# Deferring the squares, their running sum and the conv-output stores by one round in the depthwise-conv phase

A Trainium2 kernel in Tile, reviewed for correctness before it was run.

## The reference

~~~python
import numpy as np
import jax
import jax.numpy as jnp
def _softmax(x, axis=-1):
    return jax.nn.softmax(x, axis=axis)
def _gelu(x):
    return jax.nn.gelu(x, approximate=True)
def _silu(x):
    return jax.nn.silu(x)
def _sigmoid(x):
    return jax.nn.sigmoid(x)
def _layernorm(x, axis=-1, eps=1e-5):
    m = jnp.mean(x, axis=axis, keepdims=True)
    v = jnp.var(x, axis=axis, keepdims=True)
    return (x - m) / jnp.sqrt(v + eps)
def _scatter_add(tgt, idx, src, axis=0):
    return tgt.at[idx].add(src)
def _segment_sum(src, seg, n):
    return jax.ops.segment_sum(src, seg, n)
kernel_name = 'mk_conv_seq_d2_conv_nchw384_93e2cc'
def setup_inputs(seed: int = 0):
    np.random.seed(seed)
    _w = jnp.asarray
    def _rec_inputs():
        import jax
        import jax.numpy as jnp
        _gk = jax.random.key(seed)
        x = 7.572e-06 + 1 * jax.random.normal(jax.random.fold_in(_gk, 1), (32, 384, 28, 28), jnp.float32)
        return x
    x = _rec_inputs()
    def _L0_conv_setup():
        import jax, jax.numpy as jnp
        import numpy as np
        C = 384
        H = 4 * C
        EPS_LN = 1e-06
        EPS_GRN = 1e-06
        key = jax.random.key(seed)
        ks = jax.random.split(key, 8)
        x = jax.random.normal(ks[0], (32, C, 28, 28), dtype=jnp.float32)
        dw_w = jax.random.normal(ks[1], (C, 1, 7, 7), dtype=jnp.float32) * 0.02
        dw_b = jnp.zeros((C,), dtype=jnp.float32)
        ln_g = jnp.ones((C,), dtype=jnp.float32)
        ln_b = jnp.zeros((C,), dtype=jnp.float32)
        w1 = jax.random.normal(ks[2], (C, H), dtype=jnp.float32) * 0.02
        b1 = jnp.zeros((H,), dtype=jnp.float32)
        grn_g = jnp.zeros((H,), dtype=jnp.float32)
        grn_b = jnp.zeros((H,), dtype=jnp.float32)
        w2 = jax.random.normal(ks[3], (H, C), dtype=jnp.float32) * 0.02
        b2 = jnp.zeros((C,), dtype=jnp.float32)
        return {'x': x, 'dw_w': dw_w, 'dw_b': dw_b, 'ln_g': ln_g, 'ln_b': ln_b, 'w1': w1, 'b1': b1, 'grn_g': grn_g, 'grn_b': grn_b, 'w2': w2, 'b2': b2}
    _L0_conv_all = _L0_conv_setup()
    _L0_conv_in = {k: v for k, v in _L0_conv_all.items() if k in ('dw_w', 'dw_b', 'ln_g', 'ln_b', 'w1', 'b1', 'grn_g', 'grn_b', 'w2', 'b2', )}
    del _L0_conv_all
    def _L1_conv_setup():
        import jax, jax.numpy as jnp
        import numpy as np
        B, C, H, W_SP = (32, 384, 64, 64)
        R = 8
        STD = 0.02
        key = jax.random.key(seed)
        ks = jax.random.split(key, 6)
        return {'x': jax.random.normal(ks[0], (B, C, H, W_SP), dtype=jnp.float32), 'W1': jax.random.normal(ks[1], (R, C), dtype=jnp.float32) * STD, 'W2_1': jax.random.normal(ks[2], (R, C // R), dtype=jnp.float32) * STD, 'W2_2': jax.random.normal(ks[3], (R,), dtype=jnp.float32) * STD, 'W3': jax.random.normal(ks[4], (R, C), dtype=jnp.float32) * STD, 'Wfc': jax.random.normal(ks[5], (C, 3 * R), dtype=jnp.float32) * STD}
    _L1_conv_all = _L1_conv_setup()
    _L1_conv_in = {k: v for k, v in _L1_conv_all.items() if k in ('W1', 'W2_1', 'W2_2', 'W3', 'Wfc', )}
    del _L1_conv_all
    return {
        "x": x,
        "L0_conv_dw_w": _L0_conv_in["dw_w"],
        "L0_conv_dw_b": _L0_conv_in["dw_b"],
        "L0_conv_ln_g": _L0_conv_in["ln_g"],
        "L0_conv_ln_b": _L0_conv_in["ln_b"],
        "L0_conv_w1": _L0_conv_in["w1"],
        "L0_conv_b1": _L0_conv_in["b1"],
        "L0_conv_grn_g": _L0_conv_in["grn_g"],
        "L0_conv_grn_b": _L0_conv_in["grn_b"],
        "L0_conv_w2": _L0_conv_in["w2"],
        "L0_conv_b2": _L0_conv_in["b2"],
        "L1_conv_W1": _L1_conv_in["W1"],
        "L1_conv_W2_1": _L1_conv_in["W2_1"],
        "L1_conv_W2_2": _L1_conv_in["W2_2"],
        "L1_conv_W3": _L1_conv_in["W3"],
        "L1_conv_Wfc": _L1_conv_in["Wfc"],
    }
def reference(x, L0_conv_dw_w, L0_conv_dw_b, L0_conv_ln_g, L0_conv_ln_b, L0_conv_w1, L0_conv_b1, L0_conv_grn_g, L0_conv_grn_b, L0_conv_w2, L0_conv_b2, L1_conv_W1, L1_conv_W2_1, L1_conv_W2_2, L1_conv_W3, L1_conv_Wfc):
    import jax
    import jax.numpy as jnp
    def _L0_conv_ref(x, dw_w, dw_b, ln_g, ln_b, w1, b1, grn_g, grn_b, w2, b2):
        import jax, jax.numpy as jnp
        import numpy as np
        C = 384
        H = 4 * C
        EPS_LN = 1e-06
        EPS_GRN = 1e-06
        residual = x
        y = jax.lax.conv_general_dilated(x, dw_w, window_strides=(1, 1), padding=[(3, 3), (3, 3)], dimension_numbers=('NCHW', 'OIHW', 'NCHW'), feature_group_count=C)
        y = y + dw_b[None, :, None, None]
        y = jnp.transpose(y, (0, 2, 3, 1))
        mu = jnp.mean(y, axis=-1, keepdims=True)
        var = jnp.mean(jnp.square(y - mu), axis=-1, keepdims=True)
        y = (y - mu) * jax.lax.rsqrt(var + EPS_LN) * ln_g + ln_b
        y = jnp.einsum('bhwc,cf->bhwf', y, w1) + b1
        y = jax.nn.gelu(y, approximate=False)
        gx = jnp.sqrt(jnp.sum(jnp.square(y), axis=(1, 2), keepdims=True))
        nx = gx / (jnp.mean(gx, axis=-1, keepdims=True) + EPS_GRN)
        y = grn_g * (y * nx) + grn_b + y
        y = jnp.einsum('bhwf,fc->bhwc', y, w2) + b2
        y = jnp.transpose(y, (0, 3, 1, 2))
        return residual + y
    def _L1_conv_ref(x, W1, W2_1, W2_2, W3, Wfc):
        import jax, jax.numpy as jnp
        import numpy as np
        B, C, H, W_SP = (32, 384, 64, 64)
        R = 8
        STD = 0.02
        b, c, h, w = x.shape
        r = W1.shape[0]
        avg = jnp.mean(x, axis=(2, 3))
        mx = jnp.max(x, axis=(2, 3))
        mn = jnp.min(x, axis=(2, 3))
        avg_out = avg @ W1.T
        max_out = jnp.einsum('brg,rg->br', mx.reshape(b, r, c // r), W2_1) * W2_2
        min_out = mn @ W3.T
        combined = jnp.concatenate([avg_out, max_out, min_out], axis=1)
        logits = combined @ Wfc.T
        return jax.nn.sigmoid(logits[:, :, None, None] + x)
    def _gn(v, G=32, eps=1e-5):
        B_, C_, H_, W_ = v.shape
        g = v.reshape(B_, G, C_ // G, H_, W_)
        m = jnp.mean(g, axis=(2, 3, 4), keepdims=True)
        s = jnp.var(g, axis=(2, 3, 4), keepdims=True)
        return ((g - m) / jnp.sqrt(s + eps)).reshape(v.shape)
    def _ln_c(v, eps=1e-6):
        m = jnp.mean(v, axis=1, keepdims=True)
        s = jnp.var(v, axis=1, keepdims=True)
        return (v - m) / jnp.sqrt(s + eps)
    def _ln_t(v, eps=1e-5):
        m = jnp.mean(v, axis=-1, keepdims=True)
        s = jnp.var(v, axis=-1, keepdims=True)
        return (v - m) / jnp.sqrt(s + eps)
    def _to_tokens(v):
        B_, C_, H_, W_ = v.shape
        return v.reshape(B_, C_, H_ * W_).transpose(0, 2, 1)
    def _from_tokens(t, like):
        B_, C_, H_, W_ = like.shape
        return t.transpose(0, 2, 1).reshape(B_, C_, H_, W_)
    x = _L0_conv_ref(x, L0_conv_dw_w, L0_conv_dw_b, L0_conv_ln_g, L0_conv_ln_b, L0_conv_w1, L0_conv_b1, L0_conv_grn_g, L0_conv_grn_b, L0_conv_w2, L0_conv_b2)
    x = _L1_conv_ref(x, L1_conv_W1, L1_conv_W2_1, L1_conv_W2_2, L1_conv_W3, L1_conv_Wfc)
    return x
~~~

## The kernel before

This version passed the check below.

Parts that the change does not touch are left out, as marked.

~~~python
from contextlib import ExitStack
from itertools import product
import concourse.bass as bass
import concourse.tile as tile
from concourse import mybir
from concourse.masks import make_identity
from concourse._compat import with_exitstack
F32 = mybir.dt.float32
AF = mybir.ActivationFunctionType
ALU = mybir.AluOpType
AX = mybir.AxisListType
P = 128
C = 384
CB = C // P
FF = 4 * C
FB = FF // P
HW = 28
NT = HW * HW
NH = NT // 2
RH = HW // 2
R = 8
EPS = 1e-6
NQD = 4
RQ = HW // NQD
PW = 32
YR = RQ * HW
YP = RQ * PW
S0 = HW - 4
FL = 8 * PW
TC = 2 * NQD
NK = C // TC
NWARM = 54
ROWS_IN = (0, 1, 2, 3, -1, 4, -2, 5, -3, 6)
FORMS = (
# ... lines 35 to 45 left out
UPSTEPS = (
# ... lines 47 to 62 left out
FIRST_UP = (
# ... lines 64 to 79 left out
NS = len(UPSTEPS)
PLACE = {step[0]: i for i, step in enumerate(UPSTEPS)}
KT = FB // 3
SUMS = (
# ... lines 84 to 123 left out
STEPS = (
# ... lines 125 to 163 left out
UPPARTS = (("A", 0, "+20-21"), ("B", 3, "+10-11"), ("C", 3, "+00+9B"))
PARTS = (
# ... lines 166 to 176 left out
SCALED = (1, 3, 2, 0)
ND = len(STEPS)
KD = FB // 4
NQ4 = NT // 4
SLOTS = 15
UD = 2
TURNED = 10
UG = 5
# ... lines 185 to 203 left out
):
    nc = tc.nc
    B = x.shape[0]
    const = ctx.enter_context(tc.tile_pool(name="const", bufs=1))
    dram = ctx.enter_context(tc.tile_pool(name="dram", bufs=1, space=bass.MemoryType.DRAM))
    smp = ctx.enter_context(tc.tile_pool(name="smp", bufs=3))
    fs = [dram.tile([P + 1, FL], F32, name=f"fs_{cb}") for cb in range(CB)]
    yd = dram.tile([P, C, YP], F32, name="yd")
    rsd = dram.tile([P, YR], F32, name="rsd")
    u1d = dram.tile([KT, P, NS, P], F32, name="u1d")
    u2d = dram.tile([ND // UD, P, UD * KD * P], F32, name="u2d")
    ident = const.tile([P, P], F32, name="ident")
    make_identity(nc, ident)
    NV = 5 * CB + 3 * FB
    vecs = const.tile([P, NV], F32, name="vecs")
    dwb_t, lng_t, lnb_t, b2_t, w21_t = (vecs[:, i * CB : (i + 1) * CB] for i in range(5))
    b1_t, gg_t, gb_t = (vecs[:, 5 * CB + i * FB : 5 * CB + (i + 1) * FB] for i in range(3))
    b1f = const.tile([P, FB], F32, name="b1f")
    ones_f = const.tile([P, P], F32, name="ones_f")
    nc.gpsimd.memset(ones_f, 1.0)
    NQ = 3 * CB
    gate = const.tile([P, NQ, R], F32, name="gate")
    fct = const.tile([P, CB, NQ, R], F32, name="fct")
    stats = const.tile([P, NQD * YR + 2 * YP], F32, name="stats")
    ssum = stats[:, : NQD * YR]
    acc = stats[:, NQD * YR :]
    dws = const.tile([P, 1], F32, name="dws")
    nc.gpsimd.memset(stats, 0.0)
    eps_t = const.tile([P, 1], F32, name="eps_t")
    nc.gpsimd.memset(eps_t, EPS)
    yip = ctx.enter_context(tc.tile_pool(name="yip", bufs=1))
    yis = {}
    ws = const.tile([P, CB * FF], F32, name="ws")
    NU1 = 6
    u1_tiles = []
    def load_u1(t, i, pin=False):
# ... lines 240 to 242 left out
        if pin:
            tc.keep_in_program_order(ins)
        u1_tiles.append(w)
        return w
    first_u1 = {}
    NA = len(FORMS) - 1
    room = const.tile([P, CB * NT + NA * NH], F32, name="room")
# ... lines 250 to 254 left out
    EARLY_G = (0, 1)
    def load_y(b):
        yi = yis[b] = yip.tile([P, CB, NQD, YP], F32, tag="yi", name=f"yi_{b}")
# ... lines 258 to 264 left out
    def load_rb(b):
        if b == 0:
            rb = d_room[:, : NQD * YR].rearrange("p (q n) -> p q n", n=YR)
        else:
            rb = rbp.tile([P, NQD, YR], F32, tag="rb", name=f"rb_{b}")
        rbs[b] = rb
        ins = nc.sync.dma_start(
            rb,
            bass.AP(
                tensor=rsd.tensor,
                offset=rsd.offset + b * YR,
                ap=[[0, P], [B * YR, NQD], [1, YR]],
            ),
        )
        if b <= 1:
            tc.keep_in_program_order(ins)
    def load_y_part(b, yi, cb, p0, p1):
        return nc.sync.dma_start(
            yi[p0:p1, cb],
            yd.rearrange("(q b) c n -> b c q n", b=B)[b, cb * P + p0 : cb * P + p1],
        )
    def rows(v):
# ... lines 287 to 289 left out
    def normed(b, cbs=range(CB)):
        if b not in accs:
            accs[b] = (
                xp.tile([P, CB, NT], F32, tag="x", name=f"acc_{b}") if b == 1 else room_acc
# ... lines 294 to 308 left out
    def forms_up(b, names=None, eng=nc.gpsimd):
        if b not in feats:
            acc = accs.pop(b)
            o = feats[b] = {
                f"{k}{'ab'[h]}": acc[:, k, h * NH : (h + 1) * NH]
# ... lines 314 to 337 left out
    with ExitStack() as one:
        tp = one.enter_context(tc.tile_pool(name="tp", bufs=1))
        ufp = one.enter_context(tc.tile_pool(name="ufp", bufs=6))
        ycp = one.enter_context(tc.tile_pool(name="ycp", bufs=3))
        yep = one.enter_context(tc.tile_pool(name="yep", bufs=2))
        sqp = one.enter_context(tc.tile_pool(name="sqp", bufs=2))
        pscs = [
            one.enter_context(tc.tile_pool(name=f"psc{i}", bufs=4, space=bass.MemoryType.PSUM))
# ... lines 346 to 348 left out
        def bank1(name, other=0):
            return pscs[(n_now + other) % 2].tile([P, 512], F32, tag="pc", name=name)
        scr = yip.tile([P, CB, NQD, YP], F32, tag="yi", name="scr")
# ... lines 352 to 368 left out
        NN = RQ * B
        XR, TR = 2, 4
        XW = XR * 2 * NT + PW - HW
        xis = [
            room[:, CB * NT : CB * NT + XW] if n == 0 else tp.tile([P, XW], F32, name=f"xi_{n}")
            for n in range(NXI)
        ]
        xts = [tp.tile([P, HW, PW], F32, name=f"xt_{n}") for n in range(NXT)]
        tmat = [tp.tile([P, PW + TR * 2 * FL], F32, name=f"tmat_{n}") for n in range(NT2)]
        lr = tp.tile([P, CB, 2], F32, name="lr")
        mcol = tp.tile([P, FB], F32, name="mcol")
        dwb = tp.tile([P, C], F32, name="dwb")
# ... lines 381 to 389 left out
        def load_x(m, rounds=None):
            r0, r1 = rounds or (0, XR)
            for q in (0, 2, 1, 3) if m < NXI else range(NQD):
                eng = nc.scalar if m < NXI and q >= 2 else nc.sync
                base = x[:1, TC * (XR * m + r0) + 2 * q, :]
                keep(
                    eng.dma_start(
# ... lines 397 to 400 left out
                        bass.AP(
                            tensor=base.tensor,
                            offset=base.offset,
                            ap=[[C * NT, B], [TC * NT, r1 - r0], [1, 2 * NT]],
                        ),
                    )
                )
        def load_t(m, rounds=None, qs=(0, 2, 1, 3)):
            r0, r1 = rounds or (0, TR)
            cb, r = divmod((m * TR + r0) * TC, P)
            for q in qs:
                keep(
                    nc.sync.dma_start(
# ... lines 414 to 416 left out
                        bass.AP(
                            tensor=fs[cb].tensor,
                            offset=fs[cb].offset + (r + 2 * q) * FL,
                            ap=[[1, PW], [TC * FL, r1 - r0], [1, 2 * FL]],
                        ),
                    )
# ... lines 423 to 465 left out
                keep(nc.tensor.matmul(warmth[:, :P], ones_f, ones_f, start=True, stop=True))
        turn_x(0)
        load_t(0, (1, TR))
        for i in range(XR):
            load_x(1, (i, i + 1))
        turn_x(1)
        w1r = ws.rearrange("p (k f) -> p k f", f=FF)
        w1v = ws.rearrange("p (k t m c) -> p t k m c", t=KT, m=3, c=P)
        w2v = ws.rearrange("p (t k m c) -> p t k m c", t=KD, k=4, c=P)
        U1, U2, U2E = 15, 28, NK - 3
        stores = []
        SG = 24
        def kept(op):
            return lambda *args, **kw: keep(op(*args, **kw))
        def gate_weights(ends):
            kept(nc.vector.tensor_scalar)(gate[:, :CB, :], awt[:, 0], 1.0 / NT, None, ALU.mult)
            kept(nc.vector.tensor_copy)(gate[:, 2 * CB :, :], awt[:, 1])
            for cb in range(CB):
                kept(nc.vector.tensor_scalar)(
                    grp[:, cb, :], w22b, w21_t[:, cb : cb + 1], None, ALU.mult
                )
            G = C // R
            kept(nc.gpsimd.affine_select)(
                out=grp_a, in_=grp, pattern=[[P, CB], [-G, R]], compare_op=ALU.is_ge,
                fill=0.0, base=0, channel_multiplier=1,
            )
            kept(nc.gpsimd.affine_select)(
                out=gate[:, CB : 2 * CB, :], in_=grp_a, pattern=[[-P, CB], [G, R]],
                compare_op=ALU.is_ge, fill=0.0, base=G - 1, channel_multiplier=-1,
            )
            for cb in range(CB):
                kept(nc.vector.tensor_copy)(
                    fct[:, cb].rearrange("p (v q) r -> p v q r", v=3),
                    ends[cb][:, : 3 * R]
                    .rearrange("p (v r) -> p v r", v=3)
                    .unsqueeze(2)
                    .to_broadcast([P, 3, CB, R]),
                )
        pair = {}
        shared = {}
        held = tp.tile([P, 4, KD * P], F32, name="held")
        homes = {
            **{("u1", k): room[:, (i + 1) * KT * P : (i + 2) * KT * P] for i, k in enumerate("ABC")},
            **{("u2", k): room[:, i * KD * P : (i + 1) * KD * P] for i, k in enumerate("CGBDEJ")},
            **{("u2", k): held[:, i] for i, k in enumerate("AHFI")},
        }
        def blocks(which, wv, text):
            todo = sorted(terms(text), key=lambda x: (-x[0], x[1] == 9))
            return [
                (sg, shared[which, k] if m == 9 else wv[:, :, int(k), m, :]) for sg, m, k in todo
            ]
        def summed(t, blks):
            if len(blks) > 1 and blks[0][0] > 0:
                (_, a), (sg, c) = blks[:2]
                keep(nc.gpsimd.tensor_tensor(t, a, c, ALU.add if sg > 0 else ALU.subtract))
                blks = blks[2:]
            else:
                keep(nc.scalar.activation(t, blks[0][1], AF.Identity, scale=float(blks[0][0])))
                blks = blks[1:]
            for sg, blk in blks:
                keep(nc.gpsimd.tensor_tensor(t, t, blk, ALU.add if sg > 0 else ALU.subtract))
        def part_w(which, wv, name, text):
            t = homes[which, name].rearrange("p (t c) -> p t c", c=P)
            summed(t, blocks(which, wv, text))
            shared[which, name] = t
        def form_w(name, wv, text, to, dst=()):
            if not dst or dst[0] == 0:
                pair["t"] = ufp.tile([P, UD * KD, P], F32, tag="uf", name=name)
            n = wv.shape[1]
            at = dst[0] * n if dst else 0
            t = pair["t"][:, at : at + n, :]
            summed(t, blocks(name[:2], wv, text))
            if not dst:
                stores.append((n_now + 2, to, t))
            elif dst[0] == UD - 1:
                stores.append((n_now + (3 if n_now < NK - 6 else 2), to, pair["t"]))
        def end_product(dst, w, v):
            keep(
                nc.tensor.matmul(dst, w, v, start=False, stop=True, skip_group_check=True)
            )
        NC, FC = 10, 3
        def center_sums(g, pb):
            for n in range(g * FC, (g + 1) * FC):
                for cb in range(CB):
                    end_product(
                        pb[:, 2 * n : 2 * n + 2], w1r[:, cb, n * P : (n + 1) * P], lr[:, cb]
                    )
        means = room[:, : 4 * P]
        def center_means(g):
            pm = bank1(f"pm_{g}", 1)
            for i in range(4):
                f = 4 * g + i
                keep(
                    nc.tensor.matmul(
                        pm[:, i * P : (i + 1) * P], mcol[:, f : f + 1].to_broadcast([P, P]),
                        ident, start=True, stop=True,
                    )
                )
            keep(nc.scalar.activation(means, pm, AF.Identity))
        def center_w(g):
            for cb in range(CB):
                w = w1r[:, cb, 4 * g * P : 4 * (g + 1) * P]
                keep(
                    nc.vector.scalar_tensor_tensor(
                        w, w, lng_t[:, cb : cb + 1], means, ALU.mult, ALU.add
                    )
                )
        def raw1(cb):
            load(
                ws.rearrange("p (cb f) -> p cb f", f=FF)[:, cb],
                w1[cb * P : (cb + 1) * P, :],
            )
        def raw2(i):
            load(
                ws.rearrange("p (fb c) -> p fb c", c=C)[:, 4 * i : 4 * i + 4],
                w2[4 * i * P : (4 * i + 4) * P, :].rearrange("(fb p) c -> p fb c", p=P),
            )
        def load(dst, src):
            keep(nc.sync.dma_start(dst, src))
        def vectors():
            load(vrows[: 5 * CB], cvec.rearrange("v (cb p) -> (v cb) p", p=P))
            load(vrows[5 * CB : NV], fvec.rearrange("v (fb p) -> (v fb) p", p=P))
        def gate_rows():
            for v in range(2):
                load(awt[:, v], aw[v].rearrange("(cb p) r -> p cb r", p=P))
        loads = {n: [] for n in range(NK)}
        for n, f, *args in (
            (0, load_x, 2, (0, 1)), (0, load_x, 2, (1, 2)),
            (1, load_t, 1), (3, vectors),
            (2, load_x, 3, (0, 1)), (2, load_x, 3, (1, 2)),
            (3, load_x, 4, (0, 1)), (3, load_x, 4, (1, 2)),
            (13, gate_rows), (14, load, wfc[: 3 * R], wfcT), (15, load, w22b, w22.broadcast_to([P, R])),
            (4, load_t, 2), *((7 + i, raw1, i) for i in range(CB)),
            *((k - 5, load_x, k // XR, (k % XR, k % XR + 1)) for k in range(5 * XR, NK)),
            *(
                (TR * m - 6 + q, load_t, m, None, (q,))
                for m in range(3, NK // TR)
                for q in range(NQD)
            ),
            *((U2 - 3 + i, raw2, i) for i in range(3)),
        ):
            loads[n].append((f, args))
        def conv(n, pcs):
            t = tmat[n // TR % NT2]
            first, last = ROWS_IN[0], ROWS_IN[-1]
            for rows_in in (ROWS_IN[:NQD + 2], ROWS_IN[NQD + 2 : NQD + 4], ROWS_IN[NQD + 4 :]):
                for i, g, q in product(rows_in, range(2), range(NQD)):
                    xt = xts[(2 * n + g) % NXT]
                    j0, j1 = (0, NQD) if -2 < i < NQD + 1 else (0, i + 4) if i < 0 else (i - 3, NQD)
                    k0, k1 = max(0, -i + NQD - 1) // NQD, min(RQ, RQ - i // NQD)
                    m0 = PW + (n % TR * 2 + g) * FL + PW * (3 - i + j0)
                    keep(
                        nc.tensor.matmul(
                            pcs[q][PW * j0 : PW * j1, g * NN + k0 * PW : g * NN + k1 * PW],
                            t[PW * q : PW * q + HW, m0 : m0 + PW * (j1 - j0)],
                            xt[PW * q : PW * q + HW, i + NQD * k0 : i + NQD * (k1 - 1) + 1 : NQD, :],
                            start=(i == first and g == 0), stop=(i == last and g == 1),
                            skip_group_check=True,
                        )
                    )
        def settle(n, pcs, yt):
            ye = yep.tile([P, NQD, 2, NN], F32, tag="ye", name=f"ye_{n}")
            last = n == NK - 1
            for q in range(NQD):
                for g in range(2):
                    c = TC * n + 2 * q + g
                    dst, src = ye[:, q, g, :], pcs[q][:, g * NN : (g + 1) * NN]
                    if last and q >= 2:
                        keep(nc.vector.tensor_scalar(dst, src, dwb[:, c : c + 1], None, ALU.add))
                    else:
                        keep(
                            nc.scalar.activation(
                                dst, src, AF.Identity, bias=dwb[:, c : c + 1], scale=1.0
                            )
                        )
            def sums():
                for q in range(NQD):
                    keep(nc.vector.tensor_tensor(acc, acc, pcs[q][:, : 2 * NN], ALU.add))
            for h in range(2):
                keep(
                    nc.vector.transpose(
                        yt[:, 2 * h : 2 * h + 2].rearrange("p q g (k w) -> p (q g k) w", w=PW),
                        ye[:, 2 * h : 2 * h + 2].rearrange("p q g (k b) -> p (q g k) b", b=PW),
                    )
                )
            yv = yt.rearrange("p q g (k w) -> p (q g k) w", w=PW)[:, :, :HW]
            sums()
            if n >= NK - 2:
                direct(n, yt)
            sq = sqp.tile([P, TC * YR], F32, tag="sq", name=f"sq_{n}")
            keep(nc.scalar.activation(sq.rearrange("p (k w) -> p k w", w=HW), yv, AF.Square))
            for h in range(2):
                keep(
                    nc.gpsimd.tensor_tensor(
                        ssum, ssum, sq[:, h * NQD * YR : (h + 1) * NQD * YR], ALU.add
                    )
                )
        def direct(n, yt):
            c0 = (TC * n) % P
            for h in range(NQD):
                keep(
                    (nc.scalar if n == NK - 1 else nc.sync).dma_start(
                        yis[0][c0 : c0 + TC, CB - 1, h, :],
                        yt[h * B : h * B + 1].rearrange("p q g n -> p (q g) n"),
                    )
                )
        def first_image(cb):
            keep(
                nc.scalar.activation(
                    room_acc[:, cb].rearrange("p (k w) -> p k w", w=HW), rows(yis[0][:, cb]),
                    AF.Identity,
                )
            )
        accs[0] = room_acc
        for n in range(NK):
            n_now = n
            for f, args in loads[n]:
                f(*args)
            if n == NK - 2:
                warm = smp.tile([P, 1], F32, tag="warm", name="warm", bufs=1)
                nc.scalar.activation(warm, eps_t, AF.Sqrt)
            if n == NK - 1:
                for i in (UG, 2 * UG, 0):
                    for t in range(2):
                        first_u1[t, i // UG] = load_u1(t, i)
            pcs = [bank1(f"pc_{n}_{q}") for q in range(NQD)]
            conv(n, pcs)
            ends = [p[:, 2 * NN :] for p in pcs]
            if n == 6:
                end_product(ends[0][:, :NV], vrows, ident[:, :NV])
            if NC <= n < NC + FB // FC:
                center_sums(n - NC, ends[0])
            if n == SG:
                for cb in range(CB):
                    end_product(
                        ends[cb][:, : 3 * R], wfc[:, cb * P : (cb + 1) * P],
                        ident[:, : 3 * R],
                    )
            if NC + 2 <= n < NC + 2 + CB:
                center_means(n - NC - 2)
            yt = ycp.tile([P, NQD, 2, YP], F32, tag="yc", name=f"yt_{n}")
            if n + 2 < NK:
                turn_x(n + 2)
            settle(n, pcs, yt)
            if n == 6:
                keep(nc.vector.tensor_copy(vecs, ends[0][:, :NV]))
                keep(nc.vector.tensor_copy(lr[:, :, 0], lnb_t))
                keep(nc.vector.tensor_scalar(lr[:, :, 1], lng_t, -1.0 / C, None, ALU.mult))
            if NC <= n < NC + FB // FC:
                fs_now = slice((n - NC) * FC, (n - NC + 1) * FC)
                pbv = ends[0][:, : 2 * FB].rearrange("p (f v) -> p f v", v=2)[:, fs_now]
                keep(nc.vector.tensor_copy(mcol[:, fs_now], pbv[:, :, 1]))
                keep(
                    nc.vector.tensor_tensor(b1f[:, fs_now], pbv[:, :, 0], b1_t[:, fs_now], ALU.add)
                )
            if NC + 2 <= n < NC + 2 + CB:
                center_w(n - NC - 2)
            for h in range(2):
                c0 = TC * n + NQD * h
                keep(
                    nc.scalar.dma_start(
                        yd[:, c0 : c0 + NQD, :],
                        yt[:, 2 * h : 2 * h + 2].rearrange("p q g n -> p (q g) n"),
                    )
                )
            while stores and stores[0][0] <= n:
                _, dst, u = stores.pop(0)
                keep(nc.sync.dma_start(dst, u))
            if 2 <= n < CB + 1:
                sequences(n - 1)
            if n == NK - 11:
                yis[0] = yip.tile([P, CB, NQD, YP], F32, tag="yi", name="yi_0")
            for cb in range(CB):
                if n == (NK - 11, NK - 9, NK - 3)[cb]:
                    load_y_part(0, yis[0], cb, 0, P - (2 * TC if cb == CB - 1 else 0))
                if n == (NK - 7, NK - 6, NK)[cb]:
                    first_image(cb)
            if n == NK - 3:
                forms_up(0, ("q", "t", "u", "w"))
            if n == SG:
                gate_weights(ends)
                keep(nc.vector.tensor_reduce(dws, dwb, AX.X, ALU.add))
            for which, wv, n0, parts in (("u1", w1v, U1, UPPARTS), ("u2", w2v, U2, PARTS)):
                for name, r, text in parts:
                    if n == n0 - 1 + r:
                        part_w(which, wv, name, text)
            for i in range(NS):
                if n == U1 + i // 2:
                    form_w(
                        f"u1_{i}", w1v, UPSTEPS[i][1], u1d[:, :, i, :].rearrange("t p c -> p t c")
                    )
            for i in range(ND):
                if n == U2 + i * (U2E - U2) // ND:
                    form_w(
                        f"u2_{i}", w2v, STEPS[i][1],
                        u2d[i // UD].rearrange("p (u c) -> p u c", c=P), (i % UD,),
                    )
        first_image(CB - 1)
        forms_up(0, ("p", "r", "s"))
        if B > 1:
            load_y(1)
    up2 = ctx.enter_context(tc.tile_pool(name="up2", bufs=1))
    NU2 = 5
    u2_tiles = [up2.tile([P, UD * KD * P], F32, name=f"u2_{i}") for i in range(NU2 - 1)]
    u2_tiles.append(ws[:, NU1 * UG * P :])
    rbp = ctx.enter_context(tc.tile_pool(name="rbp", bufs=1))
    tep = ctx.enter_context(tc.tile_pool(name="tep", bufs=2))
    yps = [ctx.enter_context(tc.tile_pool(name=f"yp{i}", bufs=1)) for i in range(2)]
    xp = ctx.enter_context(tc.tile_pool(name="xp", bufs=2))
    dp = ctx.enter_context(tc.tile_pool(name="dp", bufs=1))
    d_room = dp.tile([P, SLOTS * KD * NQ4], F32, name="d_room")
    all_slots = [
        d_room[:, i * KD * NQ4 : (i + 1) * KD * NQ4].rearrange("p (t n) -> p t n", n=NQ4)
        for i in range(SLOTS)
    ]
    slots, reserved = list(all_slots), []
    pszs = [
        ctx.enter_context(tc.tile_pool(name=f"psz{i}", bufs=4, space=bass.MemoryType.PSUM))
        for i in range(2)
    ]
    nbanks = 0
    def bank(name):
        nonlocal nbanks
        nbanks += 1
        return pszs[(nbanks - 1) // 4 % 2].tile([P, 512], F32, tag="pz", name=name)
    def load_x(b):
        xt = x_tiles[b] = xp.tile([P, CB, NT], F32, tag="x", name=f"x_{b}")
        nc.sync.dma_start(xt, x[b].rearrange("(cb p) n -> p cb n", p=P))
    def run(hooks, key):
        for fn in hooks.get(key, ()):
            fn()
    def gelu(b, f):
        y = ys[b][:, f, :]
        ins = nc.scalar.activation(y, y, AF.Gelu, bias=b1f[:, f : f + 1], scale=1.0)
        if b == 0:
            tc.keep_in_program_order(ins)
    def stretch(f, eng):
        y = ys[0][:, f, :]
        tc.keep_in_program_order(eng.tensor_tensor(y, y, flat(rbs[0]), ALU.mult))
    def square(b, f, eng=nc.scalar):
        if f == 0:
            ssqs[b] = smp.tile([P, FB], F32, tag="ssq", name=f"ssq_{b}")
        y, to = ys[b][:, f, :], ssqs[b][:, f : f + 1]
        if eng is nc.vector:
            tc.keep_in_program_order(
                eng.scalar_tensor_tensor(
                    room[:, :NT], y, 1.0, y, ALU.mult, ALU.mult, accum_out=to
                )
            )
            return
        ins = nc.scalar.activation(
            stats[:, :NT], ys[b][:, f, :], AF.Square, accum_out=ssqs[b][:, f : f + 1]
        )
        if b == 0:
            tc.keep_in_program_order(ins)
    def up(b, hooks):
        o = feats.pop(b)
        ym = ys[b] = yps[b % 2].tile([P, FB, NT], F32, tag="y", name=f"y_{b}")
        wts, banks, zs = {}, {}, {}
        for t2 in range(0, KT, 2):
            steps = [(x[0],) + x[2:] for x in UPSTEPS]
            if b == 0 and t2 == 0:
                steps = FIRST_UP
            for i, (opnd, bk, first, acts) in enumerate(steps):
                for t in (t2, t2 + 1):
                    g, gi = divmod(PLACE[opnd], UG)
                    if (t, g) not in wts:
                        wts[t, g] = first_u1.pop((t, g), None) or load_u1(t, g * UG, b <= 1)
                    if i == 0:
                        zs[t] = {
                            f"{m}{'ab'[h]}": ym[:, 3 * t + m, h * NH : (h + 1) * NH]
                            for m in range(3)
                            for h in range(2)
                        }
                        zs[t]["E"] = tep.tile([P, NH], F32, tag="te", name=f"te_{b}_{t}")
                    z = zs[t]
                    if (t, bk) not in banks:
                        banks[t, bk] = bank(f"ph_{b}_{t}_{bk}")
                    ins = nc.tensor.matmul(
                        banks[t, bk][:, :NH], wts[t, g][:, gi, :], o[opnd],
                        start=(first == 1), stop=True, skip_group_check=True,
                    )
                    if b == 0 and t2 == 0:
                        tc.keep_in_program_order(ins)
                    for src, how, to in acts:
                        p, d = banks[t, src][:, :NH], z[to]
                        if how in ("copy", "negated"):
                            ins = nc.scalar.activation(
                                d, p, AF.Identity, scale=1.0 if how == "copy" else -1.0
                            )
                        elif how == "add":
                            ins = nc.vector.tensor_tensor(d, d, p, ALU.add)
                        elif how == "sub":
                            ins = nc.vector.tensor_tensor(d, d, p, ALU.subtract)
                        elif how == "rsub":
                            ins = nc.vector.tensor_tensor(d, p, d, ALU.subtract)
                        elif how == "plus":
                            ins = nc.vector.tensor_tensor(d, p, z["E"], ALU.add)
                        else:
                            ins = nc.vector.tensor_tensor(d, p, z["E"], ALU.subtract)
                        if b == 0 or (b == 1 and how == "copy"):
                            tc.keep_in_program_order(ins)
                    run(hooks, (t2, 2 * i + t - t2))
    def finish(part):
        keep = tc.keep_in_program_order
        mu, va, s2 = acc[:, :YR], acc[:, YP : YP + YR], ssum[:, :YR]
        if part == 1:
            raw, turned = acc[:, :YP], acc[:, YP:]
            keep(nc.vector.tensor_tensor(raw, raw, turned, ALU.add))
            keep(
                nc.vector.transpose(
                    turned.rearrange("p (k w) -> p k w", w=PW),
                    raw.rearrange("p (k b) -> p k b", b=PW),
                )
            )
            keep(
                nc.vector.tensor_scalar(
                    mu.rearrange("p (k w) -> p k w", w=HW),
                    turned.rearrange("p (k w) -> p k w", w=PW)[:, :, :HW],
                    dws, 1.0 / C, ALU.add, ALU.mult,
                )
            )
            keep(nc.vector.tensor_tensor(va, mu, mu, ALU.mult))
        elif part == 0:
            for n in (2 * YR, YR):
                keep(
                    nc.gpsimd.tensor_tensor(
                        ssum[:, :n], ssum[:, :n], ssum[:, n : 2 * n], ALU.add
                    )
                )
            forms_up(0, ("v", "x", "z"))
        elif part == 2:
            keep(nc.vector.scalar_tensor_tensor(va, s2, 1.0 / C, va, ALU.mult, ALU.subtract))
            keep(nc.vector.tensor_scalar(va, va, 0.0, EPS, ALU.max, ALU.add))
            keep(nc.scalar.activation(s2, va, AF.Sqrt))
        else:
            keep(nc.vector.reciprocal(mu, s2))
            keep(nc.sync.dma_start(rsd, mu))
            load_rb(0)
            if B > 1:
                load_rb(1)
    def grn(b):
        ssq = ssqs.pop(b)
        gx = smp.tile([P, FB], F32, tag="gx", name=f"gx_{b}")
        nc.scalar.activation(gx, ssq, AF.Sqrt)
        gs = smp.tile([P, 1], F32, tag="gs", name=f"gs_{b}")
# ... lines 912 to 914 left out
        ge = smp.tile([P, 1], F32, tag="ge", name=f"ge_{b}")
        nc.vector.tensor_scalar(ge, pg[:, 0:1], 1.0 / FF, EPS, ALU.mult, ALU.add)
        gr = smp.tile([P, 1], F32, tag="gr", name=f"gr_{b}")
        nc.vector.reciprocal(gr, ge)
        gn = smp.tile([P, FB], F32, tag="gn", name=f"gn_{b}")
        nc.vector.scalar_tensor_tensor(gn, gx, gr, gg_t, ALU.mult, ALU.mult)
        gsc = gscs[b] = smp.tile([P, FB], F32, tag="gsc", name=f"gsc_{b}")
# ... lines 922 to 926 left out
    LENT_SUMS = ("s1", "s5", "s6")
# ... lines 928 to 930 left out
    def sums(b):
        if b not in ops:
            yv = ys[b].rearrange("p (t k) n -> p t k n", k=4)
            o = {
                f"{k}{'abcd'[q]}": (yv[:, :, k, q * NQ4 : (q + 1) * NQ4], False)
                for k in range(4)
                for q in range(4)
            }
            spare = last_spare if b >= B - 2 else []
            if b >= max(1, B - 2):
                n = KD * NQ4
                if b == B - 2:
                    more = yip.tile([P, CB, NQD, YP], F32, tag="yi", name="more")
# ... lines 944 to 952 left out
        while todo:
# ... lines 954 to 956 left out
            if slots:
                d = slots.pop(0), True
            elif spare:
                d = spare.pop(0), False
            else:
                alone = [x for x in (a, c) if uses[x] == 1]
# ... lines 963 to 965 left out
                uses[alone[0]] += 1
            todo.pop(0)
            eng = nc.vector if b == 0 and name in LENT_SUMS else nc.gpsimd
            tc.keep_in_program_order(
# ... lines 970 to 974 left out
    def used(b, name):
        o, uses, spare, _ = ops[b]
        uses[name] -= 1
        if uses[name] == 0:
            place, shared = o[name]
            (slots if shared else spare).append(place)
    def down(b, hooks):
        xt = x_tiles.pop(b)
        sums(b)
        o, _, _, todo = ops[b]
        st = smp.tile([P, NQ], F32, tag="st", name=f"st_{b}")
        stq = smp.tile([P, 3, CB, 4], F32, tag="stq", name=f"stq_{b}")
# ... lines 987 to 993 left out
        for i, (opnd, _, bk, reads) in enumerate(STEPS):
            if i % UD == 0:
                wt = u2_tiles[(b * (ND // UD) + i // UD) % NU2]
                last_u2.append(nc.sync.dma_start(wt, u2d[i // UD]).ins)
                wt = wt.rearrange("p (u t c) -> p u t c", u=UD, c=P)
            first = bk not in banks
# ... lines 1000 to 1012 left out
            for sg, m, hn in terms(reads):
                h = "abcd".index(hn)
                xh = xt[:, m, :].rearrange("p (k j w) -> p j k w", j=NQD, w=HW)[:, h]
                pzh = pz[:, :NQ4].rearrange("p (k w) -> p k w", w=HW)
                op = ALU.add if sg > 0 else ALU.subtract
# ... lines 1018 to 1039 left out
        for v, op2 in enumerate((ALU.add, ALU.max, ALU.min)[: 3 if b == B - 1 else 1]):
            nc.vector.tensor_reduce(st[:, v * CB : (v + 1) * CB], stq[:, v], AX.X, op2)
        ys.pop(b)
        ops.pop(b)
        gates[b] = xt, st
    def gate_store(b):
        xt, st = gates.pop(b)
        ov = out[b].rearrange("(cb p) n -> p cb n", p=P)
        n = NQ * R
        zt = smp.tile([P, NQ, R], F32, tag="zt", name=f"zt_{b}", bufs=1)
# ... lines 1050 to 1054 left out
        lt = smp.tile([P, CB, n], F32, tag="lt", name=f"lt_{b}", bufs=1)
# ... lines 1056 to 1059 left out
        lg = smp.tile([P, CB], F32, tag="lg", name=f"lg_{b}")
# ... lines 1061 to 1069 left out
    HF = FB // 2
    V, A = nc.vector, nc.scalar
    order = [4 * t + k for k in SCALED for t in range(KD)]
    first_outs = [3 * (t2 + t) + m for t2 in (0, 2) for m in range(3) for t in range(2)]
    def adder():
        hooks = {}
        def at(step, fn, *args):
            hooks.setdefault(step, []).append(lambda: fn(*args))
        return hooks, at
    def squared(b):
# ... lines 1080 to 1179 left out
def kernel(**inputs):
# ... lines 1181 to 1186 left out
    B = x.shape[0]
# ... lines 1188 to 1203 left out
    args = [
        nc.dram_tensor(k, v.shape, mybir.dt.from_np(v.dtype), kind="ExternalInput").ap()
        for k, v in arrays.items()
    ]
    args.append(nc.dram_tensor("out_0", (B, C, NT), F32, kind="ExternalOutput").ap())
# ... lines 1209 to 1213 left out
~~~

## The change

Each conv round ends with a chain: bias on the Scalar engine, transposes on the Vector engine, then a Square on the Scalar engine, which has to wait for those transposes. The change moves the Square, the GpSimd accumulation into `ssum` and the two stores to `yd` into `squares_out`, and runs that one round later, behind the next round's bias activations. The Scalar queue then no longer stalls on transposes that have just been issued. The last two rounds keep the immediate order; the first image takes their channels straight from `yt` through `direct`.

~~~diff
--- before.py
+++ after.py
@@ -637,8 +637,10 @@
                             nc.scalar.activation(
                                 dst, src, AF.Identity, bias=dwb[:, c : c + 1], scale=1.0
                             )
                         )
+            if late:
+                late.pop()()
             def sums():
                 for q in range(NQD):
                     keep(nc.vector.tensor_tensor(acc, acc, pcs[q][:, : 2 * NN], ALU.add))
             for h in range(2):
@@ -651,14 +653,28 @@
             yv = yt.rearrange("p q g (k w) -> p (q g k) w", w=PW)[:, :, :HW]
             sums()
             if n >= NK - 2:
                 direct(n, yt)
+            if n < NK - 2:
+                late.append(lambda: squares_out(n, yt, yv))
+            else:
+                squares_out(n, yt, yv)
+        late = []
+        def squares_out(n, yt, yv):
             sq = sqp.tile([P, TC * YR], F32, tag="sq", name=f"sq_{n}")
             keep(nc.scalar.activation(sq.rearrange("p (k w) -> p k w", w=HW), yv, AF.Square))
             for h in range(2):
                 keep(
                     nc.gpsimd.tensor_tensor(
                         ssum, ssum, sq[:, h * NQD * YR : (h + 1) * NQD * YR], ALU.add
+                    )
+                )
+            for h in range(2):
+                c0 = TC * n + NQD * h
+                keep(
+                    nc.scalar.dma_start(
+                        yd[:, c0 : c0 + NQD, :],
+                        yt[:, 2 * h : 2 * h + 2].rearrange("p q g n -> p (q g) n"),
                     )
                 )
         def direct(n, yt):
             c0 = (TC * n) % P
@@ -719,16 +735,8 @@
                     nc.vector.tensor_tensor(b1f[:, fs_now], pbv[:, :, 0], b1_t[:, fs_now], ALU.add)
                 )
             if NC + 2 <= n < NC + 2 + CB:
                 center_w(n - NC - 2)
-            for h in range(2):
-                c0 = TC * n + NQD * h
-                keep(
-                    nc.scalar.dma_start(
-                        yd[:, c0 : c0 + NQD, :],
-                        yt[:, 2 * h : 2 * h + 2].rearrange("p q g n -> p (q g) n"),
-                    )
-                )
             while stores and stores[0][0] <= n:
                 _, dst, u = stores.pop(0)
                 keep(nc.sync.dma_start(dst, u))
             if 2 <= n < CB + 1:
~~~

## The check

The check is the build for the chip, then a run in the instruction-level simulator with its race detector on. The run must end, and the outputs must be finite and agree with the reference within bounds. The ways it can end:

A. it passes
B. a data race: two accesses to the same memory (SBUF, PSUM or DRAM) that nothing orders, a PSUM bank conflict among them
C. a semaphore race: a wait that different increments can meet, or an increment or clear that is not ordered with a wait and can change what the wait sees
D. deadlock or hang: instructions wait on each other for ever, whether the build finds the cycle, the simulator stops, or the run times out
E. NaN or inf turns up in an output or on the way
F. wrong values: finite, but they differ from the reference by more than the check allows
G. a read of memory that was never written or still holds another tile's data, or an access out of bounds
H. the build refuses the kernel: no space, an operand or instruction that the hardware rules do not allow, or a check of the builder such as low-precision accumulation
I. the chip stops the program with an error

## The review, before the run

**Rounds and closures.** `NK = C // TC` is 48. Rounds 0 to 45 meet `n < NK - 2` and append to `late`. Rounds 1 to 46 run `late.pop()()`, so the list never holds more than one entry. Rounds 46 and 47 call `squares_out` at once. That gives 48 squares, 96 additions into `ssum` and 96 stores, none lost or doubled. The lambda closes over the locals of its own `settle` call, so `n`, `yt` and `yv` are the right ones. `late` and `squares_out` are bound before the first call.

**`yt` slots (`ycp`, bufs=3).** `yt(n)` now has its last readers in `settle(n+1)`. `yt(n+3)` is first written in `settle(n+3)`. Three slots are enough.

**`sq`, `ye` and PSUM.** `sq` has two slots and is consumed by GpSimd directly after its Square; round 46 makes two, which fits. `ye` is still written and transposed within its round. The deferred code touches no PSUM bank. Safe.

**`ssum`.** The additions stay in program order on GpSimd, and all are issued before `finish` reads `ssum`. Safe.

**Queue order.** The kept order on the Scalar engine is bias(n+1), Square(n), store(n). Square(n) waits on transposes of round n, which precede it. No cycle is found.

**Readers of `yd`.** This is the place that deserves the least trust, since the stores moved and the loads did not. The loads of image 0 are issued in the loop body at `n == (NK - 11, NK - 9, NK - 3)[cb]`, that is at rounds 37, 39 and 45.

- cb 0 reads channels 0–127, stored by rounds 0–15. At round 37 they are long issued.
- cb 1 reads channels 128–255, from rounds 16–31. At round 39 they are issued.
- cb 2 reads `cb * P + p0 : cb * P + p1` with `p1 = P - 2 * TC = 112`, so channels 256–367. Channel 367 belongs to round 45, which stores `c0 = 360` to 367.

Before the change, round 45's two stores stood in the loop body above this load. Now round 45 is deferred (45 < 46), so its stores are emitted in `settle(46)`. The load at the end of round 45 therefore comes earlier in program order than the only writes of channels 360–367.

Tile takes dependencies from program order. The load waits for the stores up to round 44, and the later store waits for the load as a write after read. Nothing races or deadlocks; the order is simply backwards.

`direct` does not cover the gap. It runs for `n >= NK - 2` and fills partitions 112–119 and 120–127. Partitions 104–111 of `yis[0][:, 2]` come only from this load, whose source for those channels is DRAM that was never written.

The simulator holds NaN there. The DMA carries it to SBUF, `first_image(CB - 1)` copies it into `room_acc[:, 2]`, and `forms_up(0, ("p", "r", "s"))` uses it. The up-projection contracts over partitions, so image 0 is poisoned at all its tokens.

`load_y(1)` comes after the loop, when every store has been issued. Images from 1 on are unaffected.

Deferring only for `n < NK - 3`, or moving the cb 2 load behind the pop in round 46, would close the hole.

**Letter.** The cause is a read of DRAM never written. The tile `yd` as a whole has been written in part and belongs to no earlier tile, so a refusal at build is unlikely. The likely sign is NaN on the way, at the load or at the first activation after it. G is the close alternative if the simulator names the read itself. Finite wrong values need DRAM that does not start as NaN.

Chances: A 3%, B 3%, C 1%, D 2%, E 49%, F 5%, G 35%, H 1%, I 1%.

Forecast: E.

## The result

The version produced NaN or inf.

~~~text
NonfiniteError: yd_66 has 7168 nan elements, 7.142857142857142%
~~~

## The repair

A later version passed the same check. Against the failing version:

~~~diff
--- before.py
+++ after.py
@@ -648,19 +648,19 @@
                     nc.vector.transpose(
                         yt[:, 2 * h : 2 * h + 2].rearrange("p q g (k w) -> p (q g k) w", w=PW),
                         ye[:, 2 * h : 2 * h + 2].rearrange("p q g (k b) -> p (q g k) b", b=PW),
                     )
                 )
             yv = yt.rearrange("p q g (k w) -> p (q g k) w", w=PW)[:, :, :HW]
             sums()
             if n >= NK - 2:
                 direct(n, yt)
-            if n < NK - 2:
+            if n < NK - 3:
                 late.append(lambda: squares_out(n, yt, yv))
             else:
                 squares_out(n, yt, yv)
         late = []
         def squares_out(n, yt, yv):
             sq = sqp.tile([P, TC * YR], F32, tag="sq", name=f"sq_{n}")
             keep(nc.scalar.activation(sq.rearrange("p (k w) -> p k w", w=HW), yv, AF.Square))
             for h in range(2):
                 keep(
~~~

## Why

**The fault.** The stores into `yd` moved from the loop body into `squares_out`, and `if n < NK - 2:` defers `squares_out` for every round below 46. One load of `yd` in the loop depended on the old place of those stores.

`NK = C // TC` is 384 / 8 = 48. The loads for image 0 sit under `if n == (NK - 11, NK - 9, NK - 3)[cb]:`, so at rounds 37, 39 and 45. The third calls `load_y_part(0, yis[0], cb, 0, P - (2 * TC if cb == CB - 1 else 0))` with `cb` = 2. It reads channels 256 to 256 + 112 − 1 = 367.

Round n writes channels 8n to 8n + 7, so channels 360 to 367 come from round 45 alone.

- Before the change, the two `nc.scalar.dma_start` calls of round 45 stood in the loop body above the load of the same round.
- After it, 45 < 46, so `settle(45)` only appends a closure to `late`. The closure runs at `late.pop()()` in `settle(46)`.
- The load at the end of round 45 therefore stands in the code before the only stores to channels 360 to 367.

Dependencies are taken from program order. The load waits for stores up to round 44, and the late store becomes a write after that read. Nothing is unordered and nothing cycles; the data is simply not there yet.

**The message.** The load covers 112 channels × `NQD` × `YP` = 112 × 4 × 224 = 100352 elements. The missing eight channels are 8 × 4 × 224 = 7168 of them, and 8 / 112 is 7.142857 %. Both figures match `yd_66 has 7168 nan elements, 7.142857142857142%`. The count is that of the load's view of `yd`, not of the whole tile, so the check tripped on this load's source. The NaN is the simulator's fill for DRAM never written.

`direct` does not help. It runs for `n >= NK - 2` and fills partitions 112 to 127 of `yis[0][:, CB - 1]`. Partitions 104 to 111 have no other source.

**The repair.** The only changed line is `if n < NK - 3:`. Round 45 now calls `squares_out` inside its own `settle`, before the load in the loop body. Round 44 is still deferred, but its closure is popped in `settle(45)`, also before the load. All channels from 256 to 367 are then stored ahead of the read in program order, so Tile makes the load wait for them. This is a cure, since it restores the producer before the consumer.

The loads at rounds 37 and 39 read channels stored by rounds 0 to 15 and 16 to 31, so stores that come one round later still stand ahead of them. Deferring the Square and the `ssum` additions has no part in the fault; only the stores that moved with them do.

**Not settled.** The run stopped at the load's source, so how far the NaN would have spread through image 0 was not observed. How much time the deferral saves is not shown either.

## On a chip

Yes, it would do harm: the load is ordered ahead of the stores, so partitions 104 to 111 of the third channel block of image 0 would receive whatever DRAM held there, and the outputs of that image would be built on it, with nothing in the code shown to notice it. This rests on the code's order of load and stores; what such DRAM holds on a chip is not shown, nor was it run there.

## The review in hindsight

The forecast was right in letter and cause. The deciding step was to list the readers of `yd` beside the moved stores and turn both into channel ranges: "Channel 367 belongs to round 45", then "The load at the end of round 45 therefore comes earlier in program order than the only writes of channels 360–367". It also ruled out `direct` as cover by comparing its partitions 112 to 127 with the gap at 104 to 111. Its first remedy, "Deferring only for `n < NK - 3`", is the repair that passed; its second, moving the load behind the pop in round 46, was not run.

The passage on `first_image` and the up-projection goes further than the run did, since the check already stopped at the source of the load. The review also left the sign open between the load and "the first activation after it", and put 35 % on G. It had worked out the missing eight channels of 112 but did not give the share of NaN, 1 in 14, which is the figure the tool printed.

## What to carry to other kernels

When a store is put off by a round, list every load of that buffer and work out, in indices, the last round whose data each load needs. A load inside the loop that sits just behind the last producer has no slack, and a deferral of one round turns read-after-write into write-after-read. Automatic dependency tracking follows the order of the code, so it enforces the wrong order without complaint. When a NaN count appears, divide it by the sizes in the suspected access: here 8 of 112 channels fits the load of 112 channels with one round's eight missing; which round it is comes from the order of the code.
